# A change to a kernel

A Trainium2 kernel in raw Bass. Each change is traced through the code before it is run; then its result is given, and at the end why.

## The inputs

From the reference program:

~~~python
kernel_name = 'mk_xattn_ffn_d1_seqx_r4_db7af0'
~~~

The reference program's inputs, by name, type and shape:

~~~text
x: float32 [8, 256, 256]
ctx_1024: float32 [8, 77, 256]
itok_BxS_0_1023: int32 [8, 256]
itok_BxS2_0_2047: int32 [8, 77]
L0_xattn_q1_w: float32 [256, 256]
L0_xattn_q2_w: float32 [256, 256]
L0_xattn_kv1_w: float32 [512, 256]
L0_xattn_kv2_w: float32 [512, 256]
L0_xattn_proj_w: float32 [256, 256]
L0_xattn_proj_b: float32 [256]
L0_xattn_norm_w: float32 [256]
L0_xattn_lambda_1: float32 [1, 16, 1, 1]
L0_xattn_lambda_2: float32 [1, 16, 1, 1]
L0_ffn_gate_w: float32 [8, 256]
L0_ffn_gate_up_proj: float32 [8, 2048, 256]
L0_ffn_down_proj: float32 [8, 256, 1024]
~~~

## The kernel

This version passes the check below. Parts that the changes do not touch are left out, as marked.

~~~python
from contextlib import ExitStack
import numpy as np
import concourse.bass as bass
from concourse import mybir
F32 = mybir.dt.float32
BF16 = mybir.dt.bfloat16
F16 = mybir.dt.float16
I32 = mybir.dt.int32
U32 = mybir.dt.uint32
ALU = mybir.AluOpType
ACT = mybir.ActivationFunctionType
AX = mybir.AxisListType
P = 128
B, S, D = 8, 256, 256
SK = 77
H, HD = 16, 16
E, FF = 8, 1024
T = B * S
TT = T // P
TPB = S // P
KC = D // P
# ... lines 22 to 25 left out
NTP = NS * SUB
# ... lines 27 to 31 left out
KW = BG * SK
W1N, W2N = KC * 2 * FF, FC * D
EW = 2 * (W1N + W2N)
# ... lines 35 to 39 left out
LATE = [(n, half * CH // 2) for n in range(EARLY * NCH, E * NCH - 2) for half in range(2)]
# ... lines 41 to 43 left out
FILL = [FC * s + c for s, chunks in enumerate(((3, 4, 5, 6), (1, 3, 5, 6), (1, 3, 5, 6, 7), (1, 3, 5, 6, 7), (1, 2, 3, 5, 6, 7), (1, 2, 3, 5, 6, 7), (1, 2, 3, 4))) for c in chunks]
# ... lines 45 to 49 left out
def moe_attention_kernel(nc, x, ctxT, wqT, wkT, wvT, projT, proj_b, norm_w, lam1, lam2, gateT, w1, w2, out):
    ctx = ExitStack()
    with ctx:
        def sb(name, shape, dt):
            return ctx.enter_context(nc.sbuf_tensor(name, shape, dt))
        def sem(name):
            return ctx.enter_context(nc.semaphore(name))
# ... lines 57 to 75 left out
        big = carver(late, 3 * EW)
        att = carver(FB[:, :], 3072)
        setup = carver(tail, EW)
        qst = [big(H * S, BF16).rearrange("p (h q) -> p h q", h=H) for _ in range(2)]
        kst = [big(H * 2 * SK, BF16).rearrange("p (h n) -> p h n", h=H) for _ in range(2)]
        VWP = H * VW + 16
        vp = big(B * VWP).rearrange("p (b n) -> p b n", b=B)
        wq_sb = big(KC * 2 * D).rearrange("p (k n) -> p k n", k=KC)
        bias_bc = big(D)
        gate_sb = big(KC * E).rearrange("p (k n) -> p k n", k=KC)
        bn = big(TPB * 2 * 6).rearrange("p (w t n) -> p w t n", w=2, t=TPB)
        mv = big(TPB * 2 * 2).rearrange("p (w t n) -> p w t n", w=2, t=TPB)
        veps = big(TPB * 3).rearrange("p (w t) -> p w t", w=3)
        rstd = big(TPB * 3).rearrange("p (w t) -> p w t", w=3)
        big(36)
        x2 = big(TPB * D).rearrange("p (t n) -> p t n", t=TPB)
        xmid = big(TPB * D).rearrange("p (t n) -> p t n", t=TPB)
        x2s = big(TPB * 2 * D, BF16).rearrange("p (t s n) -> p t s n", t=TPB, s=2)
        ql = big(4 * S, BF16).rearrange("p (m n) -> p m n", m=4)
        pj_sb = big(KC * D).rearrange("p (k n) -> p k n", k=KC)
        ots = big(4 * 512).rearrange("p (g n) -> p g n", g=4)
        xa = big(TPB * D).rearrange("p (t n) -> p t n", t=TPB)
        xd = big(TPB * D).rearrange("p (t n) -> p t n", t=TPB)
        mT = big(S, BF16)
        o_ab = big(TPB * 2 * D).rearrange("p (t a n) -> p t a n", t=TPB, a=2)
        o_sb = o_ab[:, :, 0, :]
        mx = big(TPB * 2 * H).rearrange("p (t a h) -> p t a h", t=TPB, a=2)
        mneg = big(TPB * 2 * 2 * H, BF16).rearrange("p (t a s h) -> p t a s h", t=TPB, s=2, a=2)
# ... lines 104 to 113 stand in the diff
        ctx_sb = setup(KC * B * SK).rearrange("p (k n) -> p k n", k=KC)
        kh = [setup(4 * KW, BF16).rearrange("p (m n) -> p m n", m=4) for _ in range(2)]
        kl = [setup(4 * KW, BF16).rearrange("p (m n) -> p m n", m=4) for _ in range(2)]
        after = carver(tail, 2 * W1N)
        oT, x2T, sq_junk = after(KC * P), after(KC * P), after(D)
        split = [after(2 * CH, BF16).rearrange("p (s n) -> p s n", s=2) for _ in range(2)]
        r_rank = after(E)
        r_iota = after(P)
        r_tok = after(TT)
# ... lines 123 to 158 left out
        r_past, r_here, r_left = (rt(NS * E).rearrange("p (i e) -> p i e", e=E) for _ in range(3))
        r_last = rt(E)
        r_exf, r_lenf = rt(NS), rt(NS)
        ffb = carver(FB[:, :], 13312)
        xg = [ffb(2 * D, BF16) for _ in range(2)]
        xgT = [ffb(4 * CAP, BF16).rearrange("p (c n) -> p c n", c=4) for _ in range(2)]
        hid = [ffb(CAP) for _ in range(2)]
        hT = [ffb(2 * CAP, BF16).rearrange("p (s n) -> p s n", s=2) for _ in range(3)]
        yT = ffb(KC * CAP).rearrange("p (k n) -> p k n", k=KC)
# ... lines 168 to 173 stand in the diff
        r_idx = te(FB[:, 7424:7424 + 2 * TT * E].bitcast(U32))
        banks = ctx.enter_context(nc.psum_tensor("bank", [P, 8, 512], F32))
        bank = [banks[:, i, :] for i in range(8)]
        sc_bank, st_bank, v_bank, ot_bank = bank[0:2], bank[2:4], bank[4:6], bank[4]
        k_bank = [bank[0:4], [*bank[4:6], *bank[2:4]]]
        A5, A6, A7 = bank[5], bank[6], bank[7]
        up_bank, turn_bank = [bank[0:2], bank[2:4]], bank[7]
        first_bank = bank[6], bank[7], bank[5], bank[0]
        def turned_bank(n):
# ... lines 183 to 186 left out
        qd = [nc.dram_tensor(f"q_parts{p}", [2, QROWS, H, S], BF16, kind="Internal").ap() for p in range(2)]
        kd = [nc.dram_tensor(f"k_parts{n}", [2, 3 * HD, H, KW], BF16, kind="Internal").ap() for n in range(2)]
        xs = nc.dram_tensor("x_parts", [T + SUB * P, 2 * D], BF16, kind="Internal").ap()
# ... lines 190 to 193 left out
        wq_in = sem("wq_in")
# ... lines 195 to 203 left out
        v_mm = sem("v_mm")
        v_ready = sem("v_ready")
        zero_ready = sem("zero_ready")
        vp_ready = sem("vp_ready")
        pj_ready = sem("pj_ready")
        stack0_ready = sem("stack0_ready")
        stack1_ready = sem("stack1_ready")
        xa_in = sem("xa_in")
        x1_in = sem("x1_in")
        ln1_stats = sem("ln1_stats")
# ... lines 214 to 219 stand in the diff
        qh_ready = sem("qh_ready")
        ql_ready = sem("ql_ready")
        qd_out = sem("qd_out")
        sc_mm = sem("sc_mm")
        mx_ready = sem("mx_ready")
        mneg_ready = sem("mneg_ready")
        mt_mm = sem("mt_mm")
        mT_ready = sem("mT_ready")
        m_in = sem("m_in")
# ... lines 229 to 283 left out
        kst_in = [[sem(f"kst_in{p}{half}") for half in range(2)] for p in range(2)]
        qst_in = [[sem(f"qst_in{p}{half}") for half in range(2)] for p in range(2)]
# ... lines 286 to 291 left out
        late_hi = sem("late_hi")
        neg_ready = sem("neg_ready")
        diff_mm = sem("diff_mm")
        diff_ready = sem("diff_ready")
        late_lo = sem("late_lo")
        y_out = [sem(f"y_out{p}") for p in range(2)]
        xg_in = [sem(f"xg_in{p}") for p in range(2)]
        xg_first = [sem(f"xg_first{p}") for p in range(2)]
        block = ctx.enter_context(nc.Block())
# ... lines 301 to 326 stand in the diff
        PE_END = (("X2", Z), ("DT", Z + 2), ("DT", Z + 3), ("X2", Z + 1), ("LG", Z), ("OT", Z + 2), ("PJ", Z + 2), ("OT", Z + 3), ("LG", Z + 1),
                  ("PJ", Z + 3), ("X2", Z + 2), ("X2", Z + 3), ("LG", Z + 2), ("LG", Z + 3))
        ACT_END = (("C2", Z), ("XH", Z), ("XH", Z + 1), ("SQ", Z + 2), ("OC", Z + 2), ("C2", Z + 1), ("SQ", Z + 3), ("OC", Z + 3), ("C2", Z + 2),
                   ("XH", Z + 2), ("C2", Z + 3), ("XH", Z + 3))
        DVE_END = (("N2", Z + 1), ("XL", Z), ("DV", Z + 2), ("DV", Z + 3), ("LC", Z), ("P1", Z + 2), ("P2", Z + 2), ("LC", Z + 1), ("P1", Z + 3),
                   ("P2", Z + 3), ("XL", Z + 1), ("N2", Z + 2), ("N2", Z + 3), ("XL", Z + 2), ("LC", Z + 2), ("XL", Z + 3), ("LC", Z + 3))
        END_BANK = {("X2", Z + 1): 0, ("LG", Z): 1, ("PJ", Z + 3): 0, ("LG", Z + 1): 4, ("OT", Z + 3): 6, ("X2", Z + 2): 5, ("LG", Z + 2): 2,
                    ("X2", Z + 3): 6, ("LG", Z + 3): 1}
        def bank_no(kind, n):
            return END_BANK.get((kind, n), {"OT": 5, "PJ": 7, "X2": 7, "LG": 5}[kind])
        def steps(plan, end=None):
            rest = []
            for b in range(B + 3):
                for kind, i, ahead in plan:
                    if FIRST.get(kind, 0) <= b + ahead < B:
# ... lines 342 to 355 left out
        def score_group(g):
            u, t = g // 2, g % 2
            return t, range(3 * u, min(3 * u + 3, H))
# ... lines 359 to 381 left out
        def _(sp):
            def load_x(b):
                if b > 1:
                    sp.wait_ge(xn_ready, 2 * b if b > 2 else 2)
                sp.dma_start(xd if b == 1 else xa, x[b * S:(b + 1) * S, :].rearrange("(t p) n -> p t n", p=P)).then_inc(x1_in if b == 1 else xa_in, 16)
# ... lines 387 to 390 left out
            for k in range(KC):
                sp.dma_start(wq_sb[:, k, :], wqT[k * P:(k + 1) * P, :]).then_inc(wq_in, 16)
# ... lines 393 to 405 left out
            def load_late(j):
                n, at = LATE[j]
                if j < LSTG:
                    sp.wait_ge(pv_mm, H * B)
                elif j < LSTG + NU:
# ... lines 411 to 416 left out
            def stack_out(dst, r, parts, a, done):
                rows = dst[a, r * HD:(r + 1) * HD].rearrange("d (j half) n -> j d (half n)", half=2)
                src = parts[:, 2 * a:2 * a + 2, :].rearrange("p m n -> p (m n)")
                sp.dma_start(rows, src).then_inc(done, 16)
            def queries_out(b, a):
                if b >= 2:
                    for half in range(2):
                        sp.wait_ge(qst_in[b % 2][half], 32 * (b // 2))
# ... lines 425 to 430 left out
            def keys_in(b, half):
                heads = slice(half * H // 2, (half + 1) * H // 2)
                if b >= 2:
                    sp.wait_ge(st_mm, H * (b - 2) + (half + 1) * H // 2)
                for a in range(2):
                    n = b % BG * SK
                    sp.dma_start(kst[b % 2][64 * a:64 * a + 3 * HD, heads, a * SK:(a + 1) * SK],
                                 kd[b // BG][a, :, heads, n:n + SK]).then_inc(kst_in[b % 2][half], 16)
            def queries_in(b, half):
                heads = slice(half * H // 2, (half + 1) * H // 2)
                sp.wait_ge(qd_out, 96 * (b + 1))
                for a in range(2):
                    sp.dma_start(qst[b % 2][64 * a:64 * a + QROWS, heads, :], qd[b % 2][a, :, heads, :]).then_inc(qst_in[b % 2][half], 16)
            def shifts(b):
# ... lines 445 to 450 stand in the diff
                    sp.dma_start(qd[p][a, 3 * HD:QROWS, :, :].rearrange("r h q -> r (h q)"),
                                 qst[0][0:2].rearrange("p h q -> p (h q)")).then_inc(zq_out, 16)
            for n in range(STG):
                load_piece(n)
            def keys_out(n, a):
                sp.wait_ge(kh_ready, 4 * n + 2 * a + 2)
                stack_out(kd[n], 0, kh[n], a, kd_out[n])
                sp.wait_ge(kl_ready, 4 * n + 2 * a + 2)
                stack_out(kd[n], 1, kl[n], a, kd_out[n])
# ... lines 460 to 466 left out
            for a in range(2):
                rows = slice(64 * a, 64 * a + 2 * HD), slice(64 * a + 2 * HD, 64 * a + 3 * HD)
# ... lines 469 to 471 left out
            for half in range(2):
                queries_in(0, half)
# ... lines 474 to 481 left out
            for half in range(2):
                keys_in(1, half)
            for half in range(2):
                queries_in(1, half)
# ... lines 486 to 492 left out
                sp.dma_start(xs[T + i * P:T + (i + 1) * P, :], o_sb[:, 0, :].bitcast(BF16)).then_inc(pads_out, 16)
                sp.dma_start(out[T + i * P:T + (i + 1) * P, :], o_sb[:, 0, :]).then_inc(pads_out, 16)
            sp.wait_ge(kd_out[1], 16 * 6)
            for kind, i, b in steps(SP_PLAN):
                r = b * S + i * P
                if kind == "QI":
                    keys_in(b, i)
                    queries_in(b, i)
                if kind == "QOH":
# ... lines 502 to 507 stand in the diff
                    shifts(b)
                if kind == "XD":
                    sp.wait_ge(*((xm1_ready, TPB * b) if b > 0 else (xn_ready, 2 * TPB)))
                    sp.dma_start(xd, x[b * S:(b + 1) * S, :].rearrange("(t p) n -> p t n", p=P)).then_inc(xd_in, 16)
                if kind == "OO":
                    sp.wait_ge(xm_ready, TPB * b + i + 1)
                    sp.dma_start(out[r:r + P, :], xmid[:, i, :]).then_inc(xm_out[i], 16)
                if kind == "XD" and b == B - 1:
                    for j in range(LSTG):
                        load_late(j)
                if kind == "OX":
                    sp.wait_ge(x2l_ready, TPB * b + i + 1)
                    sp.dma_start(xs[r:r + P, :], x2s[:, i].rearrange("p s n -> p (s n)")).then_inc(x2_out[i], 16)
                if kind == "W" and piece_of(b, i) is not None and piece_of(b, i) >= SPLIT_FIRST + STG:
# ... lines 522 to 537 left out
            for s in range(NS - 1):
                for half in range(2):
                    for i in range(2):
                        turn_tile(s + 1, 2 * half + i)
                    if s == E - 2 and half == 1:
                        park_in()
                    for j in range(NU, len(LATE)):
                        if FC * s + (0, 3)[half] <= due[j] < FC * s + (3, FC)[half]:
                            load_late(j)
        @block.gpsimd
        def _(pool):
            pool_count = [0]
            def step(ins, n=pool_count):
                ins.then_inc(pool_step, 1)
# ... lines 552 to 557 left out
            def lo_part(n, quarter):
                hi, lo = parts(n)
                c = slice(quarter * CH // 4, (quarter + 1) * CH // 4)
                pool.wait_ge(w_hi, n + 1)
                nc.gpsimd.tensor_tensor(lo[:, c], stage[n % STG][:, c], hi[:, c], ALU.subtract).then_inc(w_lo, 1)
            def routing_constants():
# ... lines 564 to 575 left out
                for j, size in enumerate(CANDS):
# ... lines 577 to 592 left out
            pool.wait_ge(xn_ready, TPB)
# ... lines 594 to 596 left out
                pool.dma_start(normw[:, k:k + 1], norm_w[k * P:(k + 1) * P, :]).then_inc(smalls_in, 16)
            pool.dma_start(bias_bc, proj_b.partition_broadcast(P)).then_inc(smalls_in, 16)
            pool.dma_start(lams[:, 0, :], lam1.partition_broadcast(P)).then_inc(smalls_in, 16)
            pool.dma_start(lams[:, 1, :], lam2.partition_broadcast(P)).then_inc(smalls_in, 16)
            step(nc.gpsimd.memset(kst[1].rearrange("p h n -> p (h n)").bitcast(F32), 0.0))
            nc.gpsimd.memset(kst[1][32:64, :, 0:SK], 1.0).then_inc(stack1_ready, 1)
            nc.gpsimd.memset(kst[1][96:128, :, SK:2 * SK], 1.0).then_inc(stack1_ready, 1)
            pool.wait_ge(stack1_ready, 3)
            ln1(1)
            ln1(2)
# ... lines 607 to 618 stand in the diff
                if kind == "R2":
                    add_epsilon(1, i, mv[:, 1, i, 1:2], ln2_stats, TPB * b + i, 1.0, 1e-5, ln2_var)
                    inverse_root(1, i, ln2_var, TPB * b + i, ln2_rstd)
                if kind == "L" and piece_of(b, i // 4) is not None:
                    lo_part(piece_of(b, i // 4), i % 4)
            for i in range(TPB):
                pool.wait_ge(xm_out[i], 16 * B)
                pool.wait_ge(x2_out[i], 16 * B)
            pool.wait_ge(route_a, 1)
            step(nc.gpsimd.tensor_scalar(r_sum, r_exp, 1.0, None, ALU.add))
# ... lines 629 to 631 left out
            nc.gpsimd.tensor_tensor(r_wl, r_w, r_wh, ALU.subtract).then_inc(parts_ready, 1)
# ... lines 633 to 668 left out
        def _(act):
            def hi_part(n):
                act.wait_ge(stage_in[n % STG], 16 * (n // STG + 1))
                if n == EARLY * NCH:
                    act.wait_ge(v_ready, B)
                    keys_written(act)
                nc.scalar.activation(parts(n)[0], stage[n % STG], ACT.Copy).then_inc(w_hi, 1)
            def xnT_copy(b):
                act.wait_ge(xt_mm, b + 1)
# ... lines 678 to 683 stand in the diff
                    act.wait_ge(qd_out, 96 * b)
                nc.scalar.activation(qh[:, 2 * a:2 * a + 2, :].rearrange("p m n -> p (m n)"), (A6, A7)[a][:, :], ACT.Copy).then_inc(qh_ready, 1)
            def mt_copy(b):
# ... lines 687 to 693 stand in the diff
                if n >= 8:
                    act.wait_ge(pv_mm, 4 * (n // 4 - 1))
                nc.scalar.activation(pr[n % 8][0:SK, :], st_bank[h % 2][0:SK, :], ACT.Exp).then_inc(p_ready, 1)
            def ots_copy(b, g):
                act.wait_ge(pv_mm, H * b + 4 * g + 4)
                if TPB * b > 0:
                    act.wait_ge(dt_mm, TPB * b)
                nc.scalar.activation(ots[:, g, :], ot_bank[:, :], ACT.Copy).then_inc(ots_ready, 1)
            def square(n, i):
# ... lines 703 to 706 left out
            def oT_copy(n):
# ... lines 708 to 710 left out
                nc.scalar.activation(oT, bank[bank_no("OT", n)][:, 0:KC * P], ACT.Copy).then_inc(oT_ready, 1)
            def x2_hi(b, i):
# ... lines 713 to 715 left out
                nc.scalar.activation(x2s[:, i, 0, :], x2[:, i, :], ACT.Copy).then_inc(x2h_ready, 1)
            def x2T_copy(n):
# ... lines 718 to 720 left out
                elif n > 0:
                    act.wait_ge(lg_mm, n)
                nc.scalar.activation(x2T_of(n), bank[bank_no("X2", n)][:, 0:KC * P], ACT.Copy).then_inc(x2T_ready, 1)
            def keys_hi(n, m):
                act.wait_ge(kv_mm, 4 * n + m + 1)
                nc.scalar.activation(kh[n][:, m, :], k_bank[n][m][:, 0:KW], ACT.Copy, scale=SCALE).then_inc(kh_ready, 1)
            def values(b):
# ... lines 728 to 730 left out
                v = vp[0:SK, b, 0:H * VW].rearrange("p (h d) -> p h d", h=H)[:, :, 0:HD]
                nc.scalar.activation(v, v_bank[b % 2][0:SK, 0:D].rearrange("p (h d) -> p h d", h=H), ACT.Copy).then_inc(v_ready, 1)
            xnT_copy(0)
            for m in range(4):
                keys_hi(0, m)
            for a in range(2):
                q_hi(0, a)
            for m in range(4):
                keys_hi(1, m)
            xnT_copy(1)
            values(0)
            values(1)
            q_hi(1, 0)
# ... lines 744 to 749 stand in the diff
            values(4)
            values(5)
            mt_copy(0)
            act.wait_ge(mT_ready, 1)
            for a in range(2):
                act.dma_start(qst[0][64 * a + 48:64 * a + 50, :, :], mT[2 * H * a:2 * H * (a + 1), :]).then_inc(m_in, 16)
            values(6)
            values(7)
            q_hi(2, 0)
            q_hi(2, 1)
            exp(0, 0)
            def late_hi_part(j):
                act.wait_ge(late_in[j % LSTG], 16 * (j // LSTG + 1))
                nc.scalar.activation(late_parts(j)[0], late_stage[j % LSTG], ACT.Copy).then_inc(late_hi, 1)
            def difference(j):
                act.wait_ge(diff_mm, j + 1)
                nc.scalar.activation(late_parts(j)[1], bank[(3, 4)[j % 2]][:, :], ACT.Copy).then_inc(diff_ready, 1)
            keys_written(act)
            for kind, i, b in steps(ACT_PLAN, ACT_END):
                n = TPB * b + i
                if kind == "E":
                    exp(b, i)
                    if b == 0 and i in (2, 4):
# ... lines 773 to 780 stand in the diff
                    mt_copy(b)
                if kind == "SQ":
                    square(n, i)
                if kind == "OC":
                    oT_copy(n)
                if kind == "XH":
                    x2_hi(b, i)
                if kind == "C2":
                    x2T_copy(n)
                if kind == "H" and piece_of(b, i) is not None:
                    hi_part(piece_of(b, i))
            def xgT_copy(i):
                act.wait_ge(xgt_mm, i + 1)
                nc.scalar.activation(xgT[0][:, :, i * P:(i + 1) * P], first_bank[i][:, 0:2 * P].bitcast(BF16).rearrange("p (c n) -> p c n", c=4),
                                     ACT.Copy).then_inc(xgT_by_act, 1)
# ... lines 796 to 813 left out
            def hidden_hi(k):
# ... lines 815 to 817 left out
                nc.scalar.activation(hT[k % 3][:, 0, :], hid[k % 2], ACT.Copy).then_inc(hi_ready, 1)
            def yT_copy(s, kc):
# ... lines 820 to 822 left out
                nc.scalar.activation(yT[:, kc, :], y_bank(s, kc)[:, :], ACT.Copy).then_inc(yT_ready[kc], 1)
# ... lines 824 to 837 left out
        def _(dve):
            count = [0]
            def step(ins):
                count[0] += 1
                ins.then_inc(dve_step, 1)
                dve.wait_ge(dve_step, count[0])
            def x_of(b):
                return xd if b == 1 else xa
            def ln1_stats_of(b):
                dve.wait_ge(*((x1_in, 16) if b == 1 else (xa_in, 16 * max(b, 1))))
                for t in range(TPB):
                    if b > 0:
                        dve.wait_ge(xn_ready, TPB * b)
                    step(nc.vector.bn_stats(bn[:, 0, t, :], x_of(b)[:, t, :]))
                    nc.vector.bn_aggr(mv[:, 0, t, :], bn[:, 0, t, :]).then_inc(ln1_stats, 1)
# ... lines 853 to 859 stand in the diff
            for n in range(3):
                nc.vector.memset(bank[n][:, (462, 462, 308)[n]:512], 0.0).then_inc(bank_ready, 1)
            ln1_stats_of(0)
            ln1_norm(0)
            nc.vector.memset(qst[0].rearrange("p h q -> p (h q)").bitcast(F32), 0.0).then_inc(stack0_ready, 1)
            nc.vector.memset(o_sb[:, 0, :], 0.0).then_inc(zero_ready, 1)
            def keys_lo(n, m):
                dve.wait_ge(kh_ready, 4 * n + m + 1)
                nc.vector.scalar_tensor_tensor(out=kl[n][:, m, :], in0=k_bank[n][m][:, 0:KW], scalar=SCALE, in1=kh[n][:, m, :],
                                               op0=ALU.mult, op1=ALU.subtract).then_inc(kl_ready, 1)
# ... lines 870 to 875 left out
            nc.vector.memset(vp[:, :, 0:H * VW].rearrange("p b (h d) -> p b h d", h=H)[:, :, :, HD], 1.0).then_inc(vp_ready, 1)
            nc.vector.memset(vp[:, :, H * VW:VWP], 1.0).then_inc(vp_ready, 1)
            keys_lo(0, 3)
            ln1_stats_of(1)
            def q_lo(b, a):
                dve.wait_ge(qh_ready, 2 * b + a + 1)
                m = slice(2 * a, 2 * a + 2)
                nc.vector.tensor_tensor(ql[:, m, :].rearrange("p m n -> p (m n)"), (A6, A7)[a][:, :], qh[:, m, :].rearrange("p m n -> p (m n)"),
                                        ALU.subtract).then_inc(ql_ready, 1)
# ... lines 885 to 890 left out
            def negate(b):
# ... lines 892 to 897 left out
                nc.vector.scalar_tensor_tensor(out=lo, in0=src, scalar=-1.0, in1=hi,
                                               op0=ALU.mult, op1=ALU.subtract).then_inc(mneg_ready, 1)
# ... lines 900 to 915 left out
            step(nc.vector.tensor_tensor(lams[:, 2, :], lams[:, 1, :], lams[:, 0, :], ALU.subtract))
# ... lines 917 to 919 left out
            for kind, i, b in steps(DVE_PLAN, DVE_END):
                n = TPB * b + i
                if kind == "LS":
                    ln1_stats_of(b)
                if kind == "LN":
                    ln1_norm(b)
                if kind == "QL":
                    q_lo(b, i)
                if kind == "MX":
                    maxima(b, i)
                if kind == "NEG":
                    negate(b)
                if kind == "DV":
# ... lines 933 to 936 left out
                    u = u.rearrange("p a (h d) -> p a h d", h=H)
# ... lines 938 to 941 left out
                    step(nc.vector.tensor_tensor(o_ab[:, i].rearrange("p a (h d) -> p a h d", h=H), u[:, :, :, 0:HD],
                                                 rc.unsqueeze(3).broadcast_to([P, 2, H, HD]), ALU.mult))
                    nc.vector.tensor_tensor(o_sb[:, i, :], o_ab[:, i, 0, :], o_ab[:, i, 1, :], ALU.add).then_inc(o_ready, 1)
                if kind == "P1":
# ... lines 946 to 950 left out
                    nc.vector.scalar_tensor_tensor(out=xmid[:, i, :], in0=bank[bank_no("PJ", n)][:, 0:D], scalar=rstd[:, 2, i:i + 1], in1=xd[:, i, :],
                                                   op0=ALU.mult, op1=ALU.add).then_inc(xm1_ready, 1)
                if kind == "P2":
# ... lines 954 to 958 left out
                if kind == "N2":
# ... lines 960 to 963 left out
                    nc.vector.tensor_scalar(x2[:, i, :], xmid[:, i, :], mv[:, 1, i, 0:1], rstd[:, 1, i:i + 1],
                                            ALU.subtract, ALU.mult).then_inc(x2_ready, 1)
                if kind == "XL":
                    dve.wait_ge(x2h_ready, n + 1)
                    nc.vector.tensor_tensor(x2s[:, i, 1, :], x2[:, i, :], x2s[:, i, 0, :], ALU.subtract).then_inc(x2l_ready, 1)
                if kind == "LC":
                    if n == TT - 5:
# ... lines 971 to 976 left out
                        for c in range(2):
                            g = slice(c * TT // JL, (c + 1) * TT // JL)
                            nc.vector.tensor_copy(r_toks[:, g, :], r_tok.rearrange("p (g j) -> p g j", j=JL))
                    dve.wait_ge(lg_mm, n + 1)
                    token_logits = bank[bank_no("LG", n)][:, 0:E]
# ... lines 982 to 991 left out
            nc.vector.tensor_tensor(r_diff, r_max[:, :, 1], r_max[:, :, 0], ALU.subtract).then_inc(route_d, 1)
# ... lines 993 to 1011 left out
            step(nc.vector.tensor_tensor(r_start, r_end, r_nt, ALU.subtract))
# ... lines 1013 to 1026 left out
            for q in range(RG):
                G = 2 * TT // JL // RG
                g = slice(q * G, (q + 1) * G)
# ... lines 1030 to 1039 left out
            for q in range(RG):
                g = slice(q * G, (q + 1) * G)
# ... lines 1042 to 1049 left out
            step(nc.vector.tensor_tensor(r_here, r_here, r_past, ALU.subtract))
# ... lines 1051 to 1053 left out
            step(nc.vector.tensor_tensor(r_left, every(r_last), r_left, ALU.subtract))
# ... lines 1055 to 1068 left out
            def hidden_lo(k):
                dve.wait_ge(hi_ready, k + 1)
                nc.vector.tensor_tensor(hT[k % 3][:, 1, :], hid[k % 2], hT[k % 3][:, 0, :], ALU.subtract).then_inc(lo_ready, 1)
# ... lines 1072 to 1076 left out
            def result(c):
# ... lines 1078 to 1080 left out
                elif c >= LAST + 2:
                    dve.wait_ge(y_out[c % 2], 16 * (c // 2 - 1))
                elif c >= 2:
                    dve.wait_ge(y_out[c % 2], 16 * (c // 2))
                turned = turned_bank(c // 2)[:, c % 2 * D:(c % 2 + 1) * D]
                nc.vector.tensor_scalar(result_tile(c), turned, slot_w[:, c:c + 1], None, ALU.mult).then_inc(y_ready, 1)
            def late_lo_part(j):
                dve.wait_ge(late_hi, j + 1)
                hi, lo = late_parts(j)
                nc.vector.tensor_tensor(lo, late_stage[j % LSTG], hi, ALU.subtract).then_inc(late_lo, 1)
# ... lines 1091 to 1111 left out
        def _(pe):
            taken = {n: None for n in range(8)}
            def bank_for(n, sem_name, value):
                if taken[n]:
                    pe.wait_ge(*taken[n])
                taken[n] = (sem_name, value)
                return bank[n]
            pe.wait_ge(const_ready, 1)
            def transposed_x(b):
                pe.wait_ge(xn_ready, TPB * (b + 1))
                A = bank_for(6, xnT_ready, b + 1)
                for k in range(KC):
                    for t in range(TPB):
# ... lines 1125 to 1135 stand in the diff
                ins.then_inc(q_mm, 1)
            def scores_for_max(b, g):
                t, heads = score_group(g)
                if g == 0:
                    pe.wait_ge(kl_ready, 4)
                if g % 4 == 0 and g < 8:
                    pe.wait_ge(qst_in[b % 2][g // 4], 32 * (b // 2 + 1))
                    keys = 32 * (b // 2 + 1) if b % 2 else 32 * (b // 2) + 64 * (g == 0)
                    if keys > 0:
                        pe.wait_ge(kst_in[b % 2][g // 4], keys)
                if 12 * b + g - 1 > 0:
                    pe.wait_ge(mx_ready, 12 * b + g - 1)
                for n, h in enumerate(heads):
                    ins = nc.tensor.matmul(sc_bank[g % 2][:, 2 * SK * n:2 * SK * (n + 1)], qst[b % 2][:, h, t * P:(t + 1) * P], kst[b % 2][:, h, :],
                                           start=True, stop=True)
# ... lines 1151 to 1157 stand in the diff
            def scores(b, h):
                n = H * b + h
                if h == 0:
                    pe.wait_ge(m_in, 32 * (b + 1))
                    pe.wait_ge(kl_ready, 8)
                if n - 1 > 0:
                    pe.wait_ge(p_ready, n - 1)
                for a in range(2):
                    ins = nc.tensor.matmul(st_bank[h % 2][0:SK, a * S:(a + 1) * S], kst[b % 2][:, h, a * SK:(a + 1) * SK], qst[b % 2][:, h, :],
                                           start=True, stop=True)
                ins.then_inc(st_mm, 1)
# ... lines 1169 to 1180 left out
            def heads_to_tokens(n, i):
                pe.wait_ge(ots_ready, 4 * (n // TPB) + 4)
                for a in range(2):
                    A = bank_for((2 if n == TT - 1 else 5) + a, o_ready, n + 1)
                    for g in range(4):
                        c = a * S + i * P
                        ins = nc.tensor.transpose(A[:, g * P:(g + 1) * P], ots[:, g, c:c + P], identf[:, :])
                ins.then_inc(dt_mm, 1)
            def turned(src, src_sem, n, done, bank_no, taken_by):
                pe.wait_ge(src_sem, n + 1)
                A = bank_for(bank_no, taken_by, n + 1)
                for k in range(KC):
                    ins = nc.tensor.transpose(A[:, k * P:(k + 1) * P], src[:, k * P:(k + 1) * P], identf[:, :])
                ins.then_inc(done, 1)
            def product(src, src_sem, n, weights, width, done, bank_no, taken_by):
                pe.wait_ge(src_sem, n + 1)
                A = bank_for(bank_no, taken_by, n + 1)
                for k in range(KC):
                    ins = nc.tensor.matmul(A[:, 0:width], src[:, k * P:(k + 1) * P], weights[:, k, :], start=(k == 0), stop=(k == KC - 1))
                ins.then_inc(done, 1)
# ... lines 1201 to 1204 left out
            def keys(n):
                for m in range(4):
                    if n == 1 and m >= 2:
                        pe.wait_ge(kl_ready, m + 1)
                    for k in range(KC):
                        ins = nc.tensor.matmul(k_bank[n][m][:, 0:KW], wk_sb[:, k, m * P:(m + 1) * P], ctx_sb[:, k, n * KW:(n + 1) * KW],
                                               start=(k == 0), stop=(k == KC - 1))
                    ins.then_inc(kv_mm, 1)
            def values(b):
# ... lines 1214 to 1219 left out
                for k in range(KC):
                    ins = nc.tensor.matmul(v_bank[b % 2][0:SK, 0:D], ctx_sb[:, k, b * SK:(b + 1) * SK], wv_sb[:, k, :],
                                           start=(k == 0), stop=(k == KC - 1))
                ins.then_inc(v_mm, 1)
# ... lines 1224 to 1265 left out
                    to = bank[(3, 4)[j % 2]][:, :]
                    nc.tensor.matmul(to, identf[:, :], late_stage[j % LSTG], start=True, stop=False)
                    nc.tensor.matmul(to, nident, late_parts(j)[0], start=False, stop=True).then_inc(diff_mm, 1)
                unit[0] += n
            for kind, i, b in steps(PE_PLAN, PE_END):
                n = TPB * b + i
                if (kind, n) == PE_END[0]:
                    taken.update({0: (mx_ready, 12 * B), 1: (mx_ready, 12 * B), 2: (p_ready, H * B), 3: (p_ready, H * B), 4: (ots_ready, 4 * B)})
                if kind == "S":
# ... lines 1275 to 1282 stand in the diff
                    scores_for_max(b, i)
                if kind == "MT":
                    transposed_max(b)
                if kind == "DT":
                    heads_to_tokens(n, i)
                if kind == "OT":
                    turned(o_sb[:, i, :], o_ready, n, otr_mm, bank_no(kind, n), oT_ready)
                if kind == "PJ":
                    product(oT, oT_ready, n, pj_sb, D, pj_mm, bank_no(kind, n), xm1_ready)
                if kind == "X2":
                    turned(x2[:, i, :], x2_ready, n, x2t_mm, bank_no(kind, n), x2T_ready)
                if kind == "LG":
# ... lines 1295 to 1309 left out
            for j in range(2 * TT):
# ... lines 1311 to 1315 left out
                ins = nc.tensor.matmul(bank[2][:, 0:NTP], oneh[:, g, :, o], rtab[:, g, 0, :, o], start=(j == 0), stop=(j == 2 * TT - 1))
            ins.then_inc(route_mm, 1)
            differences(UNITS[3])
            for j in range(2 * TT):
# ... lines 1320 to 1322 left out
                ins = nc.tensor.matmul(bank[1][:, 0:2 * NTP], oneh[:, g, :, o], rtab[:, g, 1:3, :, o].rearrange("p k n -> p (k n)"),
                                       start=(j == 0), stop=(j == 2 * TT - 1))
            ins.then_inc(route_mm, 1)
            wf = WE[:, :, :].rearrange("p e n -> p (e n)")
            def turned_rows(i):
                pe.wait_ge((xg_in if i < 2 else xg_first)[i % 2], 16)
                A = first_bank[i][:, 0:2 * P].bitcast(BF16)
                for c in range(4):
                    ins = nc.tensor.transpose(A[:, c * P:(c + 1) * P], gathered(i)[:, c * P:(c + 1) * P], ident[:, :])
                ins.then_inc(xgt_mm, 1)
            def up(s, c, at):
# ... lines 1334 to 1347 left out
                terms = [(kc, wpart, part) for kc in range(KC) for wpart, part in ((0, 0), (0, 1), (1, 0))]
                for gu in range(2):
                    to = up_bank[k % 2][gu][:, :].shape_from_register(long[s % 2])
                    for z, (kc, wpart, part) in enumerate(terms):
                        o = wpart * W1N + kc * 2 * FF + gu * FF + c * P
                        ins = nc.tensor.matmul(to, wf[:, bass.ds(at + o, P)], xgT[s % 2][:, 2 * part + kc, :].shape_from_register(long[s % 2]),
                                               start=(z == 0), stop=(z == len(terms) - 1))
                ins.then_inc(g_mm, 1)
            def down(s, c, at):
# ... lines 1357 to 1360 left out
                for kc in range(KC):
# ... lines 1362 to 1365 left out
                    for wpart, part in ((0, 0), (0, 1), (1, 0)):
                        o = 2 * W1N + wpart * W2N + c * D + kc * P
                        first = c == 0 and wpart == 0 and part == 0
                        last = c == FC - 1 and wpart == 1
                        ins = nc.tensor.matmul(to, wf[:, bass.ds(at + o, P)], hT[k % 3][:, part, :].shape_from_register(long[s % 2]),
                                               start=first, stop=last, skip_group_check=True)
                ins.then_inc(d_mm, 1)
            def turned_result(s, half):
                for kc in range(KC):
                    pe.wait_ge(yT_ready[kc], s + 1)
                if 0 < 2 * s + half < 2 * NS - 1:
                    pe.wait_ge(y_ready, 2 * (2 * s + half))
                for i in range(2):
                    r = (2 * half + i) * P
                    for kc in range(KC):
                        ins = nc.tensor.transpose(turned_bank(2 * s + half)[:, i * D + kc * P:i * D + (kc + 1) * P], yT[:, kc, r:r + P], identf[:, :])
                ins.then_inc(yt_mm, 1)
# ... lines 1383 to 1393 left out
            for s in range(NS):
                for c in range(FC):
# ... lines 1396 to 1398 left out
                    elif s > 0:
# ... lines 1400 to 1410 left out
_SHAPES = {"x": (T, D), "ctxT": (D, B * SK), "wqT": (D, 2 * D), "wkT": (D, 2 * D), "wvT": (D, D), "projT": (D, D),
           "proj_b": (D,), "norm_w": (D, 1), "lam1": (H,), "lam2": (H,), "gateT": (D, E), "w1": (E, P, W1N), "w2": (E, P, W2N)}
def kernel(**inputs):
# ... lines 1414 to 1418 left out
    def by_half(w1, w2):
        return np.stack([w1, w2]).reshape(2, H // 2, 2, HD, D).transpose(4, 0, 2, 1, 3).reshape(D, 2 * D)
    arrays = {
        "x": a["x"].reshape(T, D),
        "ctxT": a["ctx_1024"].reshape(B * SK, D).T,
        "wqT": by_half(a["L0_xattn_q1_w"], a["L0_xattn_q2_w"]),
        "wkT": by_half(kv1[:D], kv2[:D]),
        "wvT": kv1[D:].T,
        "projT": a["L0_xattn_proj_w"].T,
        "proj_b": a["L0_xattn_proj_b"],
        "norm_w": a["L0_xattn_norm_w"].reshape(D, 1),
        "lam1": a["L0_xattn_lambda_1"].reshape(H),
        "lam2": a["L0_xattn_lambda_2"].reshape(H),
        "gateT": a["L0_ffn_gate_w"].T,
        "w1": a["L0_ffn_gate_up_proj"].transpose(0, 2, 1).reshape(E, KC, P, 2 * FF).transpose(0, 2, 1, 3).reshape(E, P, W1N),
        "w2": a["L0_ffn_down_proj"].transpose(0, 2, 1).reshape(E, FC, P, D).transpose(0, 2, 1, 3).reshape(E, P, W2N),
# ... lines 1435 to 1437 left out
    out = nc.dram_tensor("out", (T + SUB * P, D), F32, kind="ExternalOutput").ap()
    moe_attention_kernel(nc, *args, out)
    r = _run(nc, [{k: cont(v) for k, v in arrays.items()}], core_ids=[0])
    return r.results[0]["out"][:T].reshape(B, S, D)
~~~

## The check

Each version is built for the chip and then run in the instruction-level simulator with its race detector on. The run must end, and the outputs must be finite and agree with the reference within bounds. A version can fail by a data race, a semaphore race, a deadlock, NaN or inf, wrong values, a read of memory that it has not written, or a refusal by the build. The simulator fills memory that was never written with NaN and refuses most reads of bytes that still belong to an earlier tile.

## Change 1, to the kernel above

~~~diff
--- before.py
+++ after.py
@@ -104,10 +104,12 @@
         sumsq = big(TPB)
         rc = big(2 * H).rearrange("p (a h) -> p a h", a=2)
         lams = big(3 * H).rearrange("p (a h) -> p a h", a=3)
+        wqs = big(2 * KC * 2 * D, BF16).rearrange("p (s n) -> p s n", s=2)
         normw = big(KC)
         negh = big(2)
         xn = att(TPB * D).rearrange("p (t n) -> p t n", t=TPB)
         xnT = att(KC * S).rearrange("p (k n) -> p k n", k=KC)
+        xnT_parts = xnT.rearrange("p k n -> p (k n)").bitcast(BF16).rearrange("p (c n) -> p c n", c=2 * KC)
         qh = att(4 * S, BF16).rearrange("p (m n) -> p m n", m=4)
         wk_sb = setup(KC * 2 * D).rearrange("p (k n) -> p k n", k=KC)
         wv_sb = setup(KC * D).rearrange("p (k n) -> p k n", k=KC)
@@ -168,6 +170,7 @@
         y_sb = [ffb(D) for _ in range(2)]
         spare = carver(FB[:, 7680:13312], 5632)
         pr = [tail[:, 2 * W1N + 1024 * n:2 * W1N + 1024 * (n + 1)].bitcast(F32) for n in range(4)] + [spare(512) for _ in range(4)]
+        xns = spare(TPB * 2 * D, BF16).rearrange("p (t s n) -> p t s n", t=TPB, s=2)
         late_stage = [tail[:, 2 * W1N + CH * n:2 * W1N + CH * (n + 1)].bitcast(F32) for n in range(LSTG)]
         stage = [FB[:, 3072 + 2 * CH * n:3072 + 2 * CH * (n + 1)].bitcast(F32) for n in range(STG)]
         r_max = te(FB[:, 7168:7168 + 2 * TT * E].bitcast(F32))
@@ -214,6 +217,11 @@
         ln1_var = sem("ln1_var")
         ln1_rstd = sem("ln1_rstd")
         xn_ready = sem("xn_ready")
+        xnh_ready = sem("xnh_ready")
+        xnl_ready = sem("xnl_ready")
+        xn_turned = [sem(f"xn_turned{t}") for t in range(TPB)]
+        wqh_ready = sem("wqh_ready")
+        wql_ready = sem("wql_ready")
         xt_mm = sem("xt_mm")
         xnT_ready = sem("xnT_ready")
         q_mm = sem("q_mm")
@@ -301,26 +309,26 @@
         PE_PLAN = (
             ("DT", 0, -1), ("S", 2, 0), ("SC", 2, 1), ("S", 3, 0), ("X2", 0, -2), ("SC", 3, 1), ("S", 4, 0), ("S", 5, 0), ("PV", 0, 0),
             ("OT", 0, -1), ("S", 6, 0), ("S", 7, 0), ("SC", 4, 1), ("SC", 5, 1), ("DT", 1, -1), ("PJ", 0, -1), ("SC", 6, 1), ("S", 8, 0),
-            ("S", 9, 0), ("SC", 7, 1), ("PV", 1, 0), ("XT", 0, 3), ("LG", 0, -2), ("SC", 8, 1), ("SC", 9, 1), ("X2", 1, -2), ("S", 10, 0),
-            ("S", 11, 0), ("SC", 10, 1), ("Q", 0, 3), ("SC", 11, 1), ("OT", 1, -1), ("S", 12, 0), ("PV", 2, 0), ("S", 13, 0), ("PJ", 1, -1),
+            ("S", 9, 0), ("SC", 7, 1), ("PV", 1, 0), ("LG", 0, -2), ("SC", 8, 1), ("SC", 9, 1), ("X2", 1, -2), ("S", 10, 0),
+            ("S", 11, 0), ("SC", 10, 1), ("SC", 11, 1), ("OT", 1, -1), ("S", 12, 0), ("PV", 2, 0), ("S", 13, 0), ("Q", 0, 3), ("PJ", 1, -1),
             ("MT", 0, 1), ("S", 14, 0), ("S", 15, 0), ("LG", 1, -2), ("Q", 1, 3), ("PV", 3, 0), ("SC", 0, 2), ("S", 0, 1), ("S", 1, 1), ("SC", 1, 2))
         ACT_PLAN = (
-            ("E", 1, 0), ("E", 2, 0), ("E", 3, 0), ("C2", 0, -2), ("XH", 0, -2), ("E", 4, 0), ("E", 5, 0), ("OC", 0, -1), ("E", 6, 0), ("E", 7, 0),
-            ("SQ", 0, -1), ("OS", 0, 0), ("H", 2, 0), ("E", 8, 0), ("E", 9, 0), ("OS", 1, 0), ("XC", 0, 3), ("H", 0, 1), ("XH", 1, -2), ("E", 10, 0),
-            ("E", 11, 0), ("SQ", 1, -1), ("C2", 1, -2), ("QH", 0, 3), ("OC", 1, -1), ("E", 12, 0), ("E", 13, 0), ("OS", 2, 0), ("MC", 0, 1),
+            ("E", 1, 0), ("E", 2, 0), ("E", 3, 0), ("NH", 0, 3), ("C2", 0, -2), ("XH", 0, -2), ("E", 4, 0), ("E", 5, 0), ("OC", 0, -1), ("E", 6, 0), ("E", 7, 0),
+            ("SQ", 0, -1), ("OS", 0, 0), ("H", 2, 0), ("E", 8, 0), ("E", 9, 0), ("OS", 1, 0), ("H", 0, 1), ("XH", 1, -2), ("E", 10, 0),
+            ("E", 11, 0), ("SQ", 1, -1), ("C2", 1, -2), ("OC", 1, -1), ("E", 12, 0), ("E", 13, 0), ("OS", 2, 0), ("QH", 0, 3), ("MC", 0, 1),
             ("E", 14, 0), ("E", 15, 0), ("H", 1, 1), ("QH", 1, 3), ("OS", 3, 0), ("E", 0, 1))
         DVE_PLAN = (
-            ("QL", 1, 2), ("MX", 0, 1), ("MX", 1, 1), ("DV", 0, -1), ("MX", 2, 1), ("MX", 3, 1), ("N2", 1, -2), ("LN", 0, 3), ("MX", 4, 1),
+            ("QL", 1, 2), ("MX", 0, 1), ("MX", 1, 1), ("LN", 0, 3), ("DV", 0, -1), ("MX", 2, 1), ("MX", 3, 1), ("N2", 1, -2), ("MX", 4, 1),
             ("MX", 5, 1), ("DV", 1, -1), ("MX", 6, 1), ("MX", 7, 1), ("P1", 0, -1), ("LC", 0, -2), ("MX", 8, 1), ("MX", 9, 1), ("MX", 10, 1),
-            ("P2", 0, -1), ("MX", 11, 1), ("NEG", 0, 1), ("QL", 0, 3), ("XL", 0, -2), ("XL", 1, -2), ("P1", 1, -1), ("N2", 0, -1), ("P2", 1, -1),
+            ("P2", 0, -1), ("MX", 11, 1), ("NEG", 0, 1), ("XL", 0, -2), ("XL", 1, -2), ("QL", 0, 3), ("P1", 1, -1), ("N2", 0, -1), ("P2", 1, -1),
             ("LC", 1, -2), ("LS", 0, 4))
         POOL_PLAN = (
             ("L", 9, -1), ("L", 10, -1), ("L", 11, -1), ("L", 0, 0), ("RM", 1, -2), ("L", 1, 0), ("L", 2, 0), ("R2", 0, -2), ("R2", 1, -2),
-            ("L", 3, 0), ("RS", 0, 3), ("L", 4, 0), ("L", 5, 0), ("L", 6, 0), ("L", 7, 0), ("RS", 1, 3), ("RM", 0, -1), ("L", 8, 0))
+            ("L", 3, 0), ("RS", 0, 3), ("RS", 1, 3), ("L", 4, 0), ("L", 5, 0), ("L", 6, 0), ("NL", 0, 3), ("L", 7, 0), ("RM", 0, -1), ("L", 8, 0))
         SP_PLAN = (
-            ("QI", 1, 1), ("OX", 0, -3), ("OX", 1, -3), ("W", 2, 0), ("QOH", 0, 2), ("OO", 0, -2), ("XD", 0, -1), ("QOL", 0, 2), ("W", 0, 1),
+            ("QI", 1, 1), ("OX", 0, -3), ("OX", 1, -3), ("W", 2, 0), ("QOH", 0, 2), ("OO", 0, -2), ("XD", 0, -1), ("QOL", 0, 2), ("W", 0, 1), ("NT", 0, 3),
             ("OO", 1, -2), ("QOH", 1, 2), ("QOL", 1, 2), ("XA", 0, 4), ("W", 1, 1), ("QI", 0, 2), ("SH", 0, 1))
-        FIRST = {"XT": 3, "XC": 3, "Q": 3, "QH": 3, "QL": 2, "QOH": 2, "QOL": 2, "QI": 2, "LS": 4, "RS": 4, "LN": 4, "XA": 4, "SC": 1,
+        FIRST = {"NH": 3, "NL": 3, "NT": 3, "Q": 3, "QH": 3, "QL": 2, "QOH": 2, "QOL": 2, "QI": 2, "LS": 4, "RS": 4, "LN": 4, "XA": 4, "SC": 1,
                  "MX": 1, "W": 0}
         SPLIT_FIRST = 2
         Z = TT - 4
@@ -445,6 +453,11 @@
                 sp.wait_ge(mT_ready, b + 1)
                 for a in range(2):
                     sp.dma_start(qst[b % 2][64 * a + 48:64 * a + 50, :, :], mT[2 * H * a:2 * H * (a + 1), :]).then_inc(m_in, 16)
+            def turned_norm(b):
+                for t in range(TPB):
+                    sp.wait_ge(xnl_ready, TPB * (b - 3) + t + 1)
+                    sp.wait_ge(q_mm, 2 * b)
+                    sp.dma_start(xnT_parts[:, :, t * P:(t + 1) * P], xns[:, t].rearrange("p s (k f) -> p (s k) f", k=KC), transpose=True).then_inc(xn_turned[t], 16)
             sp.wait_ge(stack0_ready, 1)
             for p in range(2):
                 for a in range(2):
@@ -502,6 +515,8 @@
                     queries_out(b, i)
                 if kind == "QOL":
                     queries_lo_out(b, i)
+                if kind == "NT":
+                    turned_norm(b)
                 if kind == "XA":
                     load_x(b)
                 if kind == "SH":
@@ -607,12 +622,22 @@
             for n in range(SPLIT_FIRST):
                 for quarter in range(4):
                     lo_part(n, quarter)
+            for k in range(KC):
+                for c in range(2):
+                    pool.wait_ge(wqh_ready, 1)
+                    part = slice(c * D, (c + 1) * D)
+                    whole = slice((2 * k + c) * D, (2 * k + c + 1) * D)
+                    nc.gpsimd.tensor_tensor(wqs[:, 1, whole], wq_sb[:, k, part], wqs[:, 0, whole], ALU.subtract).then_inc(wql_ready, 1)
             ln1(3)
             routing_constants()
             for kind, i, b in steps(POOL_PLAN):
                 if kind == "RS":
                     add_epsilon(0, i, mv[:, 0, i, 1:2], ln1_stats, TPB * b + i, 1.0, 1e-5, ln1_var)
                     inverse_root(0, i, ln1_var, TPB * b + i, ln1_rstd)
+                if kind == "NL":
+                    for t in range(TPB):
+                        pool.wait_ge(xnh_ready, b - 2)
+                        nc.gpsimd.tensor_tensor(xns[:, t, 1, :], xn[:, t, :], xns[:, t, 0, :], ALU.subtract).then_inc(xnl_ready, 1)
                 if kind == "RM":
                     add_epsilon(2, i, sumsq[:, i:i + 1], ss_ready, TPB * b + i, 1.0 / D, 1e-6, rms_var)
                     inverse_root(2, i, rms_var, TPB * b + i, rms_ready)
@@ -678,6 +703,12 @@
                 if 2 * b > 0:
                     act.wait_ge(q_mm, 2 * b)
                 nc.scalar.activation(xnT.rearrange("p k n -> p (k n)"), A6[:, :], ACT.Copy).then_inc(xnT_ready, 1)
+            def xn_hi(b):
+                act.wait_ge(xn_ready, TPB * (b + 1))
+                if b > 3:
+                    for t in range(TPB):
+                        act.wait_ge(xn_turned[t], 16 * (b - 3))
+                nc.scalar.activation(xns[:, :, 0, :], xn, ACT.Copy).then_inc(xnh_ready, 1)
             def q_hi(b, a):
                 act.wait_ge(q_mm, 2 * b + a + 1)
                 if 96 * b > 0:
@@ -687,7 +718,7 @@
                 act.wait_ge(mt_mm, b + 1)
                 if 32 * b > 0:
                     act.wait_ge(m_in, 32 * b)
-                nc.scalar.activation(mT[0:64, :], A6[0:64, 0:S // 2].bitcast(BF16), ACT.Copy).then_inc(mT_ready, 1)
+                nc.scalar.activation(mT[0:64, :], (A6 if b == 0 else A5)[0:64, 0:S // 2].bitcast(BF16), ACT.Copy).then_inc(mT_ready, 1)
             def exp(b, h):
                 n = b * H + h
                 act.wait_ge(st_mm, n + 1)
@@ -744,6 +775,8 @@
             q_hi(1, 1)
             values(2)
             values(3)
+            act.wait_ge(wq_in, 16 * KC)
+            nc.scalar.activation(wqs[:, 0, :], wq_sb.rearrange("p k n -> p (k n)"), ACT.Copy).then_inc(wqh_ready, 1)
             hi_part(0)
             hi_part(1)
             xnT_copy(2)
@@ -773,8 +806,8 @@
                         hi_part(SPLIT_FIRST + i // 2 - 1)
                 if kind == "OS":
                     ots_copy(b, i)
-                if kind == "XC":
-                    xnT_copy(b)
+                if kind == "NH":
+                    xn_hi(b)
                 if kind == "QH":
                     q_hi(b, i)
                 if kind == "MC":
@@ -853,7 +886,9 @@
             def ln1_norm(b):
                 for t in range(TPB):
                     dve.wait_ge(ln1_rstd, TPB * b + t + 1)
-                    if b > 0:
+                    if b > 3:
+                        dve.wait_ge(xnl_ready, TPB * (b - 3))
+                    elif b > 0:
                         dve.wait_ge(xt_mm, b)
                     nc.vector.tensor_scalar(xn[:, t, :], x_of(b)[:, t, :], mv[:, 0, t, 0:1], rstd[:, 0, t:t + 1],
                                             ALU.subtract, ALU.mult).then_inc(xn_ready, 1)
@@ -1125,11 +1160,22 @@
                         ins = nc.tensor.transpose(A[:, k * S + t * P:k * S + (t + 1) * P], xn[:, t, k * P:(k + 1) * P], identf[:, :])
                 ins.then_inc(xt_mm, 1)
             def queries(b, a):
-                pe.wait_ge(wq_in, 16 * KC)
-                pe.wait_ge(xnT_ready, b + 1)
+                if b < 3:
+                    pe.wait_ge(wq_in, 16 * KC)
+                    pe.wait_ge(xnT_ready, b + 1)
+                else:
+                    pe.wait_ge(wql_ready, 4)
+                    for t in range(TPB):
+                        pe.wait_ge(xn_turned[t], 16 * (b - 2))
                 A = bank_for(6 + a, ql_ready, 2 * b + a + 1)
+                terms = [(k, wpart, part) for k in range(KC) for wpart, part in ((0, 0), (0, 1), (1, 0))]
                 for half in range(2):
                     m = 2 * a + half
+                    if b >= 3:
+                        for z, (k, wpart, part) in enumerate(terms):
+                            ins = nc.tensor.matmul(A[:, half * S:(half + 1) * S], wqs[:, wpart, (4 * k + m) * P:(4 * k + m + 1) * P],
+                                                   xnT_parts[:, KC * part + k, :], start=(z == 0), stop=(z == len(terms) - 1))
+                        continue
                     for k in range(KC):
                         ins = nc.tensor.matmul(A[:, half * S:(half + 1) * S], wq_sb[:, k, m * P:(m + 1) * P], xnT[:, k, :],
                                                start=(k == 0), stop=(k == KC - 1))
@@ -1151,7 +1197,7 @@
                 ins.then_inc(sc_mm, 1)
             def transposed_max(b):
                 pe.wait_ge(mneg_ready, b + 1)
-                A = bank_for(6, mT_ready, b + 1)
+                A = bank_for(6 if b == 0 else 5, mT_ready, b + 1)
                 for t in range(TPB):
                     ins = nc.tensor.transpose(A[0:64, t * 64:(t + 1) * 64].bitcast(BF16), mneg[:, t].rearrange("p a s h -> p (a s h)"), ident[:, :])
                 ins.then_inc(mt_mm, 1)
@@ -1275,8 +1321,6 @@
                     scores(b, i)
                 if kind == "PV":
                     weighted_values(b, i)
-                if kind == "XT":
-                    transposed_x(b)
                 if kind == "Q":
                     queries(b, i)
                 if kind == "SC":
~~~

### Trace

**Step 1. Hunks in order.**
- Buffers: `wqs` (2048 bf16) in `big`. `xnT_parts` is a bf16 view of `xnT`, [128, 4, 256]. `xns` (1024 bf16) is in `spare`.
- Semaphores: `xnh_ready`, `xnl_ready`, `xn_turned[0..1]`, `wqh_ready`, `wql_ready`.
- Plans: XT and XC go. NH (ACT), NL (Pool) and NT (SP) come. LN, Q, QH, QL and RS move.
- SP gains `turned_norm`.
- Pool gains the low part of `wqs` and the NL branch.
- ACT gains `xn_hi`, the `wqs` high copy, and bank 5 in `mt_copy` for b > 0.
- DVE: `ln1_norm` waits `xnl_ready` for b > 3.
- PE: `queries` uses three bf16 terms for b >= 3. `transposed_max` uses bank 5 for b > 0.

**Step 2. Space.** `stage`, with CH fp32 in 2*CH columns, shows that carvers count 2-byte units. `att` is 1024+1024+1024 = 3072, still exact because `xnT_parts` is only a view. `spare` is 4*1024 for `pr` plus 1024 for `xns`, 5120 of 5632. `big` has a limit of 36864. The definition of `VW` is left out; the `HD` values and ones column at index `HD` suggest 17. Through `kst` the sum is 13120, `vp` takes it to 17728, and `wq_sb` through `big(36)` to 20480. `x2`, `xmid`, `x2s`, `ql` and `pj_sb` reach 25600, and `ots`, `xa`, `xd` and `mT` 32000. `o_ab` through `lams` reach 34468, `wqs` 36516, and the last two 36524. That leaves 340 units, or 680 bytes.

**Step 3. Overlap of `xns`.** It is FB 11776..12800. `stage` ends below 7680 and `pr[7]` ends at 11776. `ffb` puts `yT` at 10240..12288 and `y_sb` from 12288 there. Those are written only after routing matmuls on PE, which has already waited on `xn_turned`. That closes the reuse.

**Step 4. Weight split.** `wqs` high is the flat copy of `wq_sb`, after `act.wait_ge(wq_in, 16 * KC)`. Pool subtracts for (k, c): `whole` starts at (2k+c)*256, which is k*512 + c*256, matching `wq_sb[:, k, part]`. Four increments meet `pe.wait_ge(wql_ready, 4)`. PE reads (4k+m)*128 = k*512 + m*128, the old block. GpSimd touches only SBUF. ACT issues the high copy before `hi_part(0)`, and Pool reaches its wait after `lo_part(1)`. No cycle.

**Step 5. Transpose shapes.** The source is `xns[:, t]` as [128, (s k), 128] with strides 256 and 128, which merge to 128. The destination has four slots indexed by s*KC+k, and PE reads `KC * part + k`. These agree. The dtype is 2-byte, 128 partitions are a multiple of 16, the issuer is SP (HWDGE), and the destination is SBUF at byte 2048 of FB. The Trainium skill's transpose conditions in "DMA: Bandwidth & Descriptors" hold, given an aligned FB base. It does not spell out the three-dimensional form; the shapes fit a swap of first and last dims. Could two transposing streams overlap, which that page warns corrupts silently? The plan issues NT from SP alone; no other transposing queue is printed in this phase.

**Step 6. Data order for b = 3, 4, 7.**
- `xn_hi(3)` waits `xn_ready` 8. `xn_hi(4)` also waits both `xn_turned` at 16, and `xn_hi(7)` at 64.
- NL(3) waits `xnh_ready` 1, then raises `xnl_ready` to 2.
- NT(3) waits 1 then 2, and `q_mm` 6, so `queries(2, 1)` has finished reading `xnT`. NT(7) waits 9, 10 and `q_mm` 14.
- `queries(3, a)` waits `xn_turned` 16, and `queries(7, a)` 80.
- `ln1_norm(4)` waits `xnl_ready` 2. Pool has read `xn` and had waited for ACT's read, so both readers are covered. `ln1_norm(3)` keeps `xt_mm` 3, and `transposed_x(2)` is the last transpose.
- Can Pool's low write hit a transpose still reading? ACT waited for it before `xnh_ready`. Can two DMAs share a `xn_turned` count? NT(b+1) needs `q_mm` from queries that waited on NT(b). Closed.

**Step 7. Removed waits.** XT carried `xn_ready` and `xt_mm`; XC carried `xnT_ready`. Printed users of the `xt_mm` and `xnT_ready` counts that XT and XC raised for b >= 3 are replaced. Block 3's `ln1_norm` must be in the DVE preamble (left out), as `FIRST["LN"]` is 4 and the old XT(3) needed it.

**Step 8. Bank 5 at the first MT.** `taken[5]` may be None at MT(1) in iteration 0, while `values(7)` on ACT reads bank 5 through `v_bank`. Does anything order them? Before MT(1), PE runs `scores(0, 2)`, which waits `p_ready` 1. ACT raises that in `exp(0, 0)`, after `values(7)`, and the ScalarE queue is strict FIFO per the Trainium skill's "TensorE: Matmul & The Clock Gate". DVE's `keys_lo` read of that bank precedes `kl_ready` 8, awaited by `scores`. Ordered.

**Step 9. Banks 5 to 7, middle iteration.** Bank 5 goes DT0, OT0, DT1, LG0, OT1, MT, LG1, each passing `taken`. MT waits OC(1), which ACT issues before MC. LG1 waits MC, which follows QH0, which needs Q0, earlier on PE. Bank 6 goes DT0, DT1, Q0, with DV1 issued on DVE before QL0. Bank 7: Q1 waits P1(1), after QL0, and PJ(1) precedes Q1. MT and MC agree on bank 6 for b = 0 and bank 5 otherwise.

**Step 10. Deadlock over the queues.** LN now precedes DV(0). It needs RS(0) and RS(1), which on Pool follow L0..L3 and R2, all fed from the previous iteration. NH on ACT needs only LN and the previous NT. NL follows L4..L6, whose high parts came from H(1, 1) last iteration, or in iteration 0 from `hi_part` at E(0, 4). SP's W(0, 1) appears to need L7, which follows NL; NL needs nothing from SP past that point. Its exact wait is left out. NT then needs NL and old `q_mm`. QH(0) needs `qd_out`, hence QOL(1, 2) after NT, and NT does not need QH. S14 and S15 need E12 and E13, placed before QH(0). XA(4) needs `xn_ready` 8 and follows NT. No cycle.

**Step 11. Values.** hi*hi, hi*lo and lo*hi are summed in fp32, with lo*lo dropped at roughly 2^-16 relative. Each half opens with `z == 0`; clearing bits leaves the first half's data intact. `ql` takes its write-after-read order through `qh_ready`, as ACT waits `qd_out`.

**Step 12. Weighing.** No fault is followed to a failure. The riskiest access is the transpose into `xnT_parts` over the bytes of `xnT`, closed by `sp.wait_ge(q_mm, 2 * b)` and the PE waits on `xn_turned`. The residual risk lies in the transpose form and in left-out lines. The forecast is that the version passes.

Verdict before the run: it passes the check (chance of passing: 82 in 100).

### Result

The version passed the check. It also gave the right result on a Trainium2 chip.

## Why change 1 passed

A near version failed with a data race:

~~~text
PsumBankConflict: PSUM bank conflict (core 0): PE WRITE(bank) and the earlier Activation READ(bank) both use PSUM bank 5, partitions 0-31, and nothing orders them: the earlier instruction is Activation instruction #24 and engine PE is only synchronized with Activation instructions through #18.
Prior Instruction I-1810 : ACT Activation wait:S[v_mm]>=6 out=[dt.float32@WE_set+32576:[[49152, 77], [17, 16], [1, 16]]] in=[dt.float32@bank_set+2560:[[4096, 77], [1, 256]], 0, 1, 0] func=ActivationFunctionType.Copy  update:S[v_ready]++1
[cut]
~~~

From that version to this one:

~~~diff
--- before.py
+++ after.py
@@ -719,5 +719,5 @@
                 if 32 * b > 0:
                     act.wait_ge(m_in, 32 * b)
-                nc.scalar.activation(mT[0:64, :], A5[0:64, 0:S // 2].bitcast(BF16), ACT.Copy).then_inc(mT_ready, 1)
+                nc.scalar.activation(mT[0:64, :], (A6 if b == 0 else A5)[0:64, 0:S // 2].bitcast(BF16), ACT.Copy).then_inc(mT_ready, 1)
             def exp(b, h):
                 n = b * H + h
@@ -1198,5 +1198,5 @@
             def transposed_max(b):
                 pe.wait_ge(mneg_ready, b + 1)
-                A = bank_for(5, mT_ready, b + 1)
+                A = bank_for(6 if b == 0 else 5, mT_ready, b + 1)
                 for t in range(TPB):
                     ins = nc.tensor.transpose(A[0:64, t * 64:(t + 1) * 64].bitcast(BF16), mneg[:, t].rearrange("p a s h -> p (a s h)"), ident[:, :])
~~~

The easiest place to break is the first transposed maximum. Bank 5 is also `v_bank[1]`: ACT's `values(b)` with odd b reads it, and that read is not recorded in PE's `taken`. ACT issues `values(5)` just before `mt_copy(0)`, so PE's `transposed_max(0)` needs another bank or its own wait.

In the near version it used `bank_for(5, mT_ready, b + 1)` for every b. The message shows an ACT read of bank 5 with `wait:S[v_mm]>=6`, which is `values(5)`. PE was synchronized with ACT only through #18, while the read is #24. The PE write is likely `transposed_max(0)`, since only its bank choice and the matching copy differ.

`bank_for(6 if b == 0 else 5, mT_ready, b + 1)` keeps the first one in bank 6, whose readers `taken` does record; `v_bank` and `k_bank` never include it. From b = 1 bank 5 is safe: `scores(0, 2)` waits `p_ready` 1, raised by `exp(0, 0)`, which ACT issues after `values(7)`.

The deciding rule is the message's: two engines on one PSUM bank and the same partitions must be ordered. The PSUM skill page states the same collision on hardware. The near version on a chip: not run.

The trace in hindsight. The forecast was right. Step 8 decided the b > 0 side: `values(7)`, `exp(0, 0)` and `p_ready` 1 recount correctly. The b = 0 side was not tested: step 9 only says "MT and MC agree on bank 6 for b = 0", without asking about `values(5)`, the near version's fault. Recounted and correct: 36524 of 36864 in step 2, `xns` at 11776 to 12800, and the waits 6, 14, 64 and 80 in step 6. Left-out lines carry the `stage` end in step 3, the place of `ln1_norm(3)` in step 7 and the exact W wait in step 10. The simulator and chip results settle the transpose form doubted in step 5 for this kernel.

To carry over. When a PSUM write moves to another bank, list every earlier reader of that bank, including prologue readers under another bank name that the bank bookkeeping does not record, and check the first trip separately from later ones.
